# Splitting the first ternary weight matrix into two column halves, and moving the final threshold count on the tensor and scalar engines

A Trainium2 kernel in raw Bass, reviewed for correctness before it was run.

## The reference

~~~python
import numpy as np
import jax
import jax.numpy as jnp
def _softmax(x, axis=-1):
    return jax.nn.softmax(x, axis=axis)
def _gelu(x):
    return jax.nn.gelu(x, approximate=True)
def _silu(x):
    return jax.nn.silu(x)
def _sigmoid(x):
    return jax.nn.sigmoid(x)
def _layernorm(x, axis=-1, eps=1e-05):
    m = jnp.mean(x, axis=axis, keepdims=True)
    v = jnp.var(x, axis=axis, keepdims=True)
    return (x - m) / jnp.sqrt(v + eps)
def _scatter_add(tgt, idx, src, axis=0):
    return tgt.at[idx].add(src)
def _segment_sum(src, seg, n):
    return jax.ops.segment_sum(src, seg, n)
kernel_name = 'mk_vit_tower_cls_d1_tok_img768_r4_0d3323'
def setup_inputs(seed: int=0):
    np.random.seed(seed)
    _w = jnp.asarray
    def _rec_inputs():
        import jax
        import jax.numpy as jnp
        _rk = jax.random.key(seed)
        x = -0.00016672 + 0.999947 * jax.random.normal(jax.random.fold_in(_rk, 1), (16, 128, 128, 3), jnp.float32)
        cls_tok = 0.02 * jax.random.normal(jax.random.fold_in(_rk, 5), (1, 1, 192), jnp.float32)
        return (x, cls_tok)
    x, cls_tok = _rec_inputs()
    def _L0_tok_setup():
        import jax, jax.numpy as jnp
        import numpy as np
        PATCH = 16
        D_MODEL = 192
        def _patchify(imgs, p):
            B, H, Wd, C = imgs.shape
            nh, nw = (H // p, Wd // p)
            x = imgs.reshape(B, nh, p, nw, p, C)
            x = x.transpose(0, 1, 3, 2, 4, 5)
            return x.reshape(B, nh * nw, p * p * C)
        key = jax.random.key(seed)
        k1, k2 = jax.random.split(key)
        B, H, W_, C = (64, 96, 96, 3)
        imgs = jax.random.normal(k1, (B, H, W_, C), dtype=jnp.float32)
        patch_dim = PATCH * PATCH * C
        W = jax.random.normal(k2, (patch_dim, D_MODEL), dtype=jnp.float32) * (1.0 / np.sqrt(patch_dim))
        b = jnp.zeros((D_MODEL,), dtype=jnp.float32)
        return {'imgs': imgs, 'W': W, 'b': b}
    _L0_tok_all = _L0_tok_setup()
    _L0_tok_in = {k: v for k, v in _L0_tok_all.items() if k in ('W', 'b')}
    del _L0_tok_all
    def _L0_attn_setup():
        import jax, jax.numpy as jnp
        import numpy as np
        B, N, D = (4, 2048, 192)
        H, DH = (12, 64)
        INNER = H * DH
        key = jax.random.key(seed)
        k0, k1, k2 = jax.random.split(key, 3)
        return {'x': jax.random.normal(k0, (B, N, D), dtype=jnp.float32), 'w_qkv': jax.random.normal(k1, (D, INNER), dtype=jnp.float32) * 0.02, 'temp': jnp.ones((H, 1), dtype=jnp.float32), 'w_out': jax.random.normal(k2, (INNER, D), dtype=jnp.float32) * 0.02, 'b_out': jnp.zeros((D,), dtype=jnp.float32)}
    _L0_attn_all = _L0_attn_setup()
    _L0_attn_in = {k: v for k, v in _L0_attn_all.items() if k in ('w_qkv', 'temp', 'w_out', 'b_out')}
    del _L0_attn_all
    def _L0_ffn_setup():
        import jax, jax.numpy as jnp
        import numpy as np
        def _layernorm(x, gamma, beta, eps=1e-05):
            mu = jnp.mean(x, axis=-1, keepdims=True)
            var = jnp.mean(jnp.square(x - mu), axis=-1, keepdims=True)
            return (x - mu) * jax.lax.rsqrt(var + eps) * gamma + beta
        def _sparse_ternary_linear(x, W, b, sparsity):
            absW = jnp.abs(W)
            scale = jnp.mean(absW)
            thresh = jnp.quantile(absW, sparsity)
            q = jnp.sign(W) * (absW > thresh).astype(W.dtype)
            return jnp.einsum('bnd,hd->bnh', x, q * scale) + b
        key = jax.random.key(seed)
        ks = jax.random.split(key, 8)
        B, N, D, H = (32, 256, 192, 768)
        return {'x': jax.random.normal(ks[0], (B, N, D), dtype=jnp.float32), 'ln1_g': jnp.ones((D,), jnp.float32), 'ln1_b': jnp.zeros((D,), jnp.float32), 'W1': jax.random.normal(ks[1], (H, D), dtype=jnp.float32) * 0.02, 'b1': jnp.zeros((H,), jnp.float32), 'ln2_g': jnp.ones((H,), jnp.float32), 'ln2_b': jnp.zeros((H,), jnp.float32), 'W2': jax.random.normal(ks[2], (D, H), dtype=jnp.float32) * 0.02, 'b2': jnp.zeros((D,), jnp.float32), 'sparsity': jnp.float32(0.5)}
    _L0_ffn_all = _L0_ffn_setup()
    _L0_ffn_in = {k: v for k, v in _L0_ffn_all.items() if k in ('ln1_g', 'ln1_b', 'W1', 'b1', 'ln2_g', 'ln2_b', 'W2', 'b2', 'sparsity')}
    del _L0_ffn_all
    return {'x': x, 'cls_tok': cls_tok, 'L0_tok_W': _L0_tok_in['W'], 'L0_tok_b': _L0_tok_in['b'], 'L0_attn_w_qkv': _L0_attn_in['w_qkv'], 'L0_attn_temp': _L0_attn_in['temp'], 'L0_attn_w_out': _L0_attn_in['w_out'], 'L0_attn_b_out': _L0_attn_in['b_out'], 'L0_ffn_ln1_g': _L0_ffn_in['ln1_g'], 'L0_ffn_ln1_b': _L0_ffn_in['ln1_b'], 'L0_ffn_W1': _L0_ffn_in['W1'], 'L0_ffn_b1': _L0_ffn_in['b1'], 'L0_ffn_ln2_g': _L0_ffn_in['ln2_g'], 'L0_ffn_ln2_b': _L0_ffn_in['ln2_b'], 'L0_ffn_W2': _L0_ffn_in['W2'], 'L0_ffn_b2': _L0_ffn_in['b2'], 'L0_ffn_sparsity': _L0_ffn_in['sparsity']}
def reference(x, cls_tok, L0_tok_W, L0_tok_b, L0_attn_w_qkv, L0_attn_temp, L0_attn_w_out, L0_attn_b_out, L0_ffn_ln1_g, L0_ffn_ln1_b, L0_ffn_W1, L0_ffn_b1, L0_ffn_ln2_g, L0_ffn_ln2_b, L0_ffn_W2, L0_ffn_b2, L0_ffn_sparsity):
    import jax
    import jax.numpy as jnp
    def _L0_tok_ref(imgs, W, b):
        import jax, jax.numpy as jnp
        import numpy as np
        PATCH = 16
        D_MODEL = 192
        def _patchify(imgs, p):
            B, H, Wd, C = imgs.shape
            nh, nw = (H // p, Wd // p)
            x = imgs.reshape(B, nh, p, nw, p, C)
            x = x.transpose(0, 1, 3, 2, 4, 5)
            return x.reshape(B, nh * nw, p * p * C)
        x = _patchify(imgs, PATCH)
        return jnp.einsum('bnd,de->bne', x, W) + b
    def _L0_attn_ref(x, w_qkv, temp, w_out, b_out):
        import jax, jax.numpy as jnp
        import numpy as np
        B, N, D = (4, 2048, 192)
        H, DH = (12, 64)
        INNER = H * DH
        b, n, _ = x.shape
        h = temp.shape[0]
        w = (x @ w_qkv).reshape(b, n, h, -1).transpose(0, 2, 1, 3)
        norm = jnp.sqrt(jnp.sum(w * w, axis=2, keepdims=True))
        w_normed = w / jnp.maximum(norm, 1e-12)
        logits = jnp.sum(w_normed * w_normed, axis=-1) * temp
        Pi = jax.nn.softmax(logits, axis=-1)
        Pi_norm = Pi / (jnp.sum(Pi, axis=-1, keepdims=True) + 1e-08)
        dots = jnp.einsum('bhn,bhnd->bhd', Pi_norm, w * w)[:, :, None, :]
        attn = 1.0 / (1.0 + dots)
        out = -(w * Pi[..., None]) * attn
        out = out.transpose(0, 2, 1, 3).reshape(b, n, -1)
        return out @ w_out + b_out
    def _L0_ffn_ref(x, ln1_g, ln1_b, W1, b1, ln2_g, ln2_b, W2, b2, sparsity):
        import jax, jax.numpy as jnp
        import numpy as np
        def _layernorm(x, gamma, beta, eps=1e-05):
            mu = jnp.mean(x, axis=-1, keepdims=True)
            var = jnp.mean(jnp.square(x - mu), axis=-1, keepdims=True)
            return (x - mu) * jax.lax.rsqrt(var + eps) * gamma + beta
        def _sparse_ternary_linear(x, W, b, sparsity):
            absW = jnp.abs(W)
            scale = jnp.mean(absW)
            thresh = jnp.quantile(absW, sparsity)
            q = jnp.sign(W) * (absW > thresh).astype(W.dtype)
            return jnp.einsum('bnd,hd->bnh', x, q * scale) + b
        h = _layernorm(x, ln1_g, ln1_b)
        h = _sparse_ternary_linear(h, W1, b1, sparsity)
        h = jax.nn.gelu(h)
        h = _layernorm(h, ln2_g, ln2_b)
        h = _sparse_ternary_linear(h, W2, b2, sparsity)
        return h
    h = _L0_tok_ref(x, L0_tok_W, L0_tok_b)
    h = jnp.concatenate([jnp.broadcast_to(cls_tok, (h.shape[0], 1, h.shape[2])), h], axis=1)
    h = h + _L0_attn_ref(_layernorm(h, axis=-1), L0_attn_w_qkv, L0_attn_temp, L0_attn_w_out, L0_attn_b_out)
    h = h + _L0_ffn_ref(_layernorm(h, axis=-1), L0_ffn_ln1_g, L0_ffn_ln1_b, L0_ffn_W1, L0_ffn_b1, L0_ffn_ln2_g, L0_ffn_ln2_b, L0_ffn_W2, L0_ffn_b2, L0_ffn_sparsity)
    return h
_drawn_inputs = setup_inputs
def setup_inputs(seed=0):
    import zlib
    import numpy as np
    out = dict(_drawn_inputs(seed))
    spreads = {'L0_tok_b': (0.0, 0.1),
     'L0_attn_temp': (1.0, 0.6),
     'L0_attn_b_out': (0.0, 0.1),
     'L0_ffn_ln1_g': (1.0, 0.2),
     'L0_ffn_ln1_b': (0.0, 0.296),
     'L0_ffn_b1': (0.0, 0.1),
     'L0_ffn_ln2_g': (1.0, 0.2),
     'L0_ffn_ln2_b': (0.0, 0.279),
     'L0_ffn_b2': (0.0, 0.1)}
    factors = {'cls_tok': 7.082, 'L0_attn_w_qkv': 8.0, 'L0_attn_w_out': 8.0}
    for name, (base, spread) in spreads.items():
        noise = np.random.default_rng([zlib.crc32(name.encode()), seed]).standard_normal(out[name].shape)
        drawn = base * np.exp(spread * noise) if base else spread * noise
        out[name] = jnp.asarray(drawn.astype(out[name].dtype))
    for name, factor in factors.items():
        out[name] = (out[name] * factor).astype(out[name].dtype)
    return out
~~~

## The kernel before

This version passed the check below.

Parts that the change does not touch are left out, as marked.

~~~python
from contextlib import ExitStack
import numpy as np
import concourse.bass as bass
from concourse import mybir
from concourse.alu_op_type import AluOpType as ALU
ACT = mybir.ActivationFunctionType
AX = mybir.AxisListType
F32 = mybir.dt.float32
BF16 = mybir.dt.bfloat16
I32 = mybir.dt.int32
F16 = mybir.dt.float16
U16 = mybir.dt.uint16
P = 128
BATCH = 16
PATCHES = 64
SEQ = PATCHES + 1
D = 192
HALF = D // 2
HID = 768
C = HID // P
HEADS = 12
IPT = P // PATCHES
TILES = BATCH // IPT
EPS = 1e-5
N_W = HID * D
WCOLS = N_W // P
HI_ROUNDS = 15
LO_ROUNDS = 16
ROUNDS = HI_ROUNDS + LO_ROUNDS
FOLD = SEQ // 2
BIG = 3.0e38
LIFT = 2.0 ** 127
ROUND_MAGIC = 1.5 * 2.0 ** 23
MCH = WCOLS // P
ONES_CH = 2
ONES_COLS = ONES_CH * P
EARLY = 2
ATTN_PLAN = [(0, 1, 2, 3), (0, 2, 3), (0, 1, 2, 3), (0, 1, 2, 3), (0, 1, 2, 3), (0, 1)]
assert EARLY + TILES + sum(map(len, ATTN_PLAN)) == ROUNDS and len(ATTN_PLAN) == TILES - 2
LAST_ROUNDS = len(ATTN_PLAN) - 1
PROJECT_0 = 2
CLS_WITH = 3
# ... lines 43 to 45 left out
def vit_block(nc, x_t, cls_tok, tok_w, rows3, w_qkv, temp_cols, w_out, ln1_gb, w1_flat, w1_t, b1,
              ln2_gb, w2_t, sparsity, head_cols, rows_ident, out):
    ctx = ExitStack()
    with ctx:
        def sb(name, shape, dt=F32):
            return ctx.enter_context(nc.sbuf_tensor(name, shape, dt))
        def pb(name, shape, dt=F32):
            return ctx.enter_context(nc.psum_tensor(name, shape, dt))
        def sem(name):
            return ctx.enter_context(nc.semaphore(name))
# ... lines 56 to 231 left out
        low_step = sem("low_step")
        select_step = sem("select_step")
        next_ready = sem("next_ready")
        next_all = sem("next_all")
        thresh_ready = sem("thresh_ready")
        tern_step = sem("tern_step")
        scale_ready = sem("scale_ready")
        gb_ready = sem("gb_ready")
# ... lines 240 to 242 left out
        rows_ready = sem("rows_ready")
        N_ATTN = 3
        N_FFN = 4
        CLS = TILES
        JOBS = [(t, 0, P) for t in range(TILES)]
        JOBS.insert(CLS_WITH + 1, (CLS, P, BATCH))
        NJ = len(JOBS)
        starts = [EARLY + TILES + sum(map(len, ATTN_PLAN[:i])) for i in range(len(ATTN_PLAN))]
        rounds_of = {i: {place: starts[i] + k for k, place in enumerate(places)}
                     for i, places in enumerate(ATTN_PLAN)}
        block = ctx.enter_context(nc.Block())
        def job(i):
            t, col, n = JOBS[i]
            return t, CLS_WITH if t == CLS else t, col, n, h1c[:] if t == CLS else h1[:, t, :]
        def last_job(t):
            return t + 2 if t >= CLS_WITH else t + 1
        def width(t):
            return P + BATCH if t == CLS_WITH else P
        def stores_before(i, j):
            return sum(1 if t == CLS else IPT for t, _, _ in JOBS[i:j:2])
        @block.sync
        def _(sp):
            sp.dma_start(x_sb[:, 0], x_t[0]).then_inc(x_in[0], 16)
            sp.dma_start(flat[0], w1_flat).then_inc(flat_in[0], 16)
            sp.dma_start(x_sb[:, 1], x_t[1]).then_inc(x_in[1], 16)
            sp.dma_start(h0c[:], cls_tok.partition_broadcast(BATCH)).then_inc(row_in, 16)
            sp.dma_start(rows3_sb[:], rows3.partition_broadcast(P)).then_inc(row_in, 16)
            for t in range(2, TILES):
                sp.dma_start(x_sb[:, t], x_t[t]).then_inc(x_in[t], 16)
                if t == 3:
                    sp.dma_start(wqkv_sb[:], w_qkv).then_inc(wqkv_in, 16)
            sp.dma_start(wout_sb[:], w_out).then_inc(attn_in, 16)
            sp.dma_start(w1t_sb[:], w1_t).then_inc(ffn_in, 16)
            sp.dma_start(w1q[HALF:HALF + 1, 1, :], b1).then_inc(ffn_in, 16)
            sp.dma_start(ln1gb_sb[:], ln1_gb).then_inc(ffn_in, 16)
            sp.dma_start(ln2gb_sb[:], ln2_gb).then_inc(ffn_in, 16)
            for i, (t, _, n) in enumerate(JOBS):
                sp.wait_ge(fin_step, 2 * (i + 1))
# ... lines 281 to 288 left out
        def turn_bank(f):
            return ps_t if f % 2 == 0 else ps_b[:, 0, :]
        def embed_bank(t):
            return (ps_o, ps_b[:, 1, :], ps_l)[t % 3]
        def ffn_turn_bank(j):
            return ps_c if j % 2 == 0 else ps_l
        def hidden_bank(j):
            return ps_w if j % 2 == 0 else ps_b
        def contract_bank(j):
            return ps_t if j % 2 == 0 else ps_o
        def cands(r):
            return r + 1 if r < HI_ROUNDS else r + 2
        @block.tensor
        def _(pe):
            def count(r, both=False):
                pe.wait_ge(mask_ready, r + 1)
                for m in range(2):
                    chunks = MCH if both or m == 0 else ONES_CH
                    for k in range(chunks):
                        last = nc.tensor.matmul(cnt_part[:, m:m + 1], cmask[:, m, k * P:(k + 1) * P],
                                                twos_bf[:, both:both + 1], start=(k == 0), stop=(k == chunks - 1))
                last.then_inc(part_done, 1)
            def total(r, both=False):
                pe.wait_ge(part_copied, r + 1)
                if not both:
                    nc.tensor.matmul(cnt_all, ones_bf[:], half_n[:], start=True, stop=False)
                    nc.tensor.matmul(cnt_all, ones_bf[:], part[:, 0:2], start=False, stop=False)
                    last = nc.tensor.matmul(cnt_all, ones_bf[:], part[:, 2:4], start=False, stop=True)
                else:
                    last = nc.tensor.matmul(cnt_all, ones_bf[:], part[:, 0:4:3], start=True, stop=True)
                last.then_inc(count_done, 1)
            def embed(t, ks):
# ... lines 321 to 332 left out
            def turn_hn(f):
# ... lines 334 to 337 left out
                for k in range(2):
                    last = nc.tensor.transpose(turn_bank(f)[0:HALF, k * P:k * P + n],
                                               hn[0:n, f % 2, k * HALF:(k + 1) * HALF], ident[0:n, 0:n])
                last.then_inc(hn_turned, 1)
            def project(t, cs):
# ... lines 343 to 371 left out
            def spread(t, cs):
# ... lines 373 to 379 left out
                for c in cs:
                    last = nc.tensor.matmul(ps_b[:, c // 3, (c % 3) * 2 * (SEQ + 1):(c % 3 + 1) * 2 * (SEQ + 1)],
                                            hrows_sb[:, c, :], pi[:, :, :].rearrange("h b n -> h (b n)"),
                                            start=True, stop=True)
                if cs[-1] == C - 1:
                    last.then_inc(spread_done, 1)
            def combine(t, cs):
                if cs[0] == 0:
                    pe.wait_ge(oT_ready, t + 1)
                    if t == 0:
                        pe.wait_ge(attn_in, 16 * N_ATTN)
                    if t >= 1:
                        pe.wait_ge(h1_ready, t)
                for c in cs:
                    last = nc.tensor.matmul(ps_o[:, 0:D], oT[:, t % 2, c, :], wout_sb[:, c, :],
                                            start=(c == 0), stop=(c == C - 1))
                if cs[-1] == C - 1:
                    last.then_inc(out_done, 1)
            def combine_cls():
                pe.wait_ge(ocls_ready, TILES)
                pe.wait_ge(h1_ready, TILES)
                for c in range(C):
                    last = nc.tensor.matmul(ps_o[0:BATCH, 0:D], ocls[:, c, :], wout_sb[:, c, :],
                                            start=(c == 0), stop=(c == C - 1))
                last.then_inc(out_done, 1)
            def beta_row():
                pe.wait_ge(tern_step, 4)
                pe.wait_ge(bet_ready, 1)
                for c in range(C):
                    nc.tensor.matmul(ps_t[:, 0:D], bet_b[:, c, :], w2q[:, c, :], start=(c == 0), stop=(c == C - 1))
            def column_sums():
                pe.wait_ge(w2g_ready, C)
                for c in range(C):
                    last = nc.tensor.matmul(ps_t[:, D:2 * D], ones[:], w2g[:, c, 0:D],
                                            start=(c == 0), stop=(c == C - 1))
                last.then_inc(rows_done, 1)
            def turn_yn(t):
                pe.wait_ge(yn_ready, t + 1)
                if t == 0:
                    pe.wait_ge(gb_ready, 2)
                if t == 1:
                    pe.wait_ge(exp_done, 2 * TILES)
                if t >= 2:
                    pe.wait_ge(yT_ready, 2 * (t - 1))
                if t == CLS_WITH:
                    pe.wait_ge(ync_ready, 1)
                bank = ffn_turn_bank(t)
                for k in range(2):
                    at = 128 + k * width(t)
                    last = nc.tensor.transpose(bank[0:HALF, at:at + P], yn[:, t % 2, k * HALF:(k + 1) * HALF], ident)
                    if t == CLS_WITH:
                        last = nc.tensor.transpose(bank[0:HALF, at + P:at + P + BATCH],
                                                   ync[:, k * HALF:(k + 1) * HALF], ident[0:BATCH, 0:BATCH])
                last.then_inc(yn_turned, 1)
            def hidden(t):
                n = width(t)
                pe.wait_ge(yT_ready, 2 * (t + 1))
                if t == 0:
                    pe.wait_ge(tern_step, 2)
                    pe.wait_ge(w_copied, TILES)
                if t == 1:
                    pe.wait_ge(inv_sum_ready, TILES)
                if t >= 2:
                    pe.wait_ge(gl_ready, t - 1)
                for c in range(C):
                    for k in range(2):
                        last = nc.tensor.matmul(hidden_bank(t)[:, c // 3, (c % 3) * n:(c % 3 + 1) * n],
                                                w1q[0:HALF + k, k, c * P:(c + 1) * P], yT[0:HALF + k, t % 2, k, 0:n],
                                                start=(k == 0), stop=(k == 1))
                last.then_inc(hid_done, 1)
            def contract(i):
                _, ht, at, n, _ = job(i)
                dst = contract_bank(i)
                pe.wait_ge(gl_ready, ht + 1)
                if i >= 2:
                    pe.wait_ge(fin_step, 2 * (i - 1))
                if i == 0:
                    pe.wait_ge(rows_ready, 2)
                if i == 1:
                    pe.wait_ge(h1_ready, TILES + 1)
                for c in range(C):
                    nc.tensor.matmul(dst[0:n, 0:D + 1], gl[:, ht % 2, c, at:at + n], w2g[:, c, :],
                                     start=(c == 0), stop=(c == C - 1))
                pe.wait_ge(gsum_ready, ht + 1)
                nc.tensor.matmul(dst[0:n, D + 1:D + 2], gsum[:, ht % 2, at:at + n], ones[:, 0:1],
                                 start=True, stop=True).then_inc(ffn_done, 1)
            pe.wait_ge(ones_set, 4)
            embed(0, range(C))
            for r in range(EARLY):
                count(r)
                embed(1, range(3 * r, 3 * r + 3))
                total(r)
            pe.wait_ge(consts_in, 16)
            for t in range(TILES):
# ... lines 474 to 479 left out
                elif t == TILES - 1:
                    project(1, range(0, 4))
                count(EARLY + t)
                turn_hn(t)
                total(EARLY + t)
            logits(0)
            project(1, range(4, C))
            turn_hn(TILES)
            for s in range(TILES):
                rr = rounds_of.get(s, {})
                ahead = s + 1 < TILES
                if s == 1:
                    pe.wait_ge(abs_done, 2)
                    pe.wait_ge(mask_ready, rr[0] + 1)
                    nc.tensor.matmul(asum_all, ones[:], asum[:], start=True, stop=True)
                if 0 in rr:
                    count(rr[0])
                if 2 <= s < TILES - 1:
                    project(s + 1, range(1, 2))
                if 0 in rr:
                    total(rr[0])
                if 1 <= s < TILES - 1:
                    project(s + 1, range(1 if s == 1 else 2, 5))
                if s == LAST_ROUNDS + 1:
                    count(ROUNDS, both=True)
                if 1 in rr:
                    count(rr[1])
                if 1 <= s < TILES - 1:
                    project(s + 1, range(5, C))
                if s == LAST_ROUNDS + 1:
                    total(ROUNDS, both=True)
                if 1 in rr:
                    total(rr[1])
                early = 3 if rr else C
                if s >= 2:
                    combine(s - 2, range(0, early))
                if not ahead:
                    turn_yn(0)
                at = C - 1 if s == 1 else 1
                spread(s, range(0, at))
                if 2 in rr:
                    count(rr[2])
                spread(s, range(at, at + 1))
                if 2 in rr:
                    total(rr[2])
                if at + 1 < C:
                    spread(s, range(at + 1, C))
                if s >= 2 and rr:
                    combine(s - 2, range(3, 4))
                if 3 in rr:
                    count(rr[3])
                if s >= 2 and rr:
                    combine(s - 2, range(4, 5))
                if 3 in rr:
                    total(rr[3])
                if s >= 2 and rr:
                    combine(s - 2, range(5, C))
                if ahead:
                    logits(s + 1)
                if s + 2 < TILES:
                    project(s + 2, range(0, 1))
            hidden(0)
            turn_yn(1)
            combine(TILES - 2, range(C))
# ... lines 544 to 560 left out
        def _(act):
# ... lines 562 to 578 left out
            def copy_hT(f):
                act.wait_ge(hn_turned, f + 1)
                src = turn_bank(f)[0:HALF, 0:2 * P].rearrange("p (k n) -> p k n", k=2)
                if f == 0:
                    nc.scalar.copy(hT_all[:, :, P:P + 1], src[:, :, 0:1]).then_inc(hT_ready, 1)
# ... lines 584 to 586 left out
            def w_parts(t):
# ... lines 588 to 593 left out
                else:
                    yield (ps_w[:, :, 0:3 * P].rearrange("p k (j n) -> p k j n", n=PATCHES),
                           lambda buf: buf[:, t % 2, :, :, 0:PATCHES])
            def square_w(t):
                act.wait_ge(w_done, t + 1)
                if t >= 2:
# ... lines 600 to 624 left out
            def take_yT(t):
# ... lines 626 to 631 left out
                for k in range(2):
                    nc.scalar.activation(yT[0:HALF, t % 2, k, 0:n], ffn_turn_bank(t)[0:HALF, 128 + k * n:128 + (k + 1) * n],
                                         ACT.Identity, scale=gb1_s[:, 0, k:k + 1], bias=gb1_s[:, 1, k:k + 1])\
                        .then_inc(yT_ready, 1)
            def gelu(t):
                n = width(t)
                act.wait_ge(hid_done, t + 1)
                if t >= 2:
                    act.wait_ge(ffn_done, last_job(t - 2))
                src = hidden_bank(t)[:, :, 0:3 * n].rearrange("p k (c n) -> p k c n", n=n)
                dst = gl[:, t % 2, :, 0:n].rearrange("p (k c) n -> p k c n", k=2)
                nc.scalar.activation(dst, src, ACT.Gelu_apprx_tanh).then_inc(gl_ready, 1)
                act.wait_ge(gl_ready, t + 1)
                if t >= 2:
                    act.wait_ge(gsum_ready, t - 1)
                nc.scalar.activation(glsq[:, t % 2, :, 0:n], gl[:, t % 2, :, 0:n], ACT.Square).then_inc(glsq_ready, 1)
            def gamma_w2():
                act.wait_ge(gb_ready, 2)
                act.wait_ge(tern_step, 4)
                for c in range(C):
                    nc.scalar.activation(w2g[:, c, 0:D], w2q[:, c, :], ACT.Copy, scale=gb2_s[:, 0, c:c + 1])\
                        .then_inc(w2g_ready, 1)
            def lift_hi(m):
                act.wait_ge(halves_ready, m + 1)
                nc.scalar.activation(hi_value[:, m, :], hi16[:, m, :], ACT.Copy, scale=65536.0).then_inc(hi_value_ready, 1)
            def magnitudes(m):
                nc.scalar.activation(absw[:, m, :], flat[m], ACT.Abs, accum_out=asum[:, m:m + 1]).then_inc(abs_done, 1)
            for r in range(EARLY):
                lift_hi(r)
                signs_of(r)
                copy_part(r)
            act.wait_ge(flat_in[0], 16)
            magnitudes(0)
            for t in range(TILES):
                r = EARLY + t
                signs_of(r)
                copy_part(r)
# ... lines 669 to 672 left out
                if t == PROJECT_0 + 2:
                    act.wait_ge(w_done, 1)
                    nc.scalar.copy(wcls[:], ps_w[:, :, 0:3 * (P + 1)].rearrange("p k (c n) -> p k c n", n=P + 1)
                                   [:, :, :, P]).then_inc(wcls_copied, 1)
                    square_w(0)
                    copy_w(0)
            for s in range(TILES):
                rr = rounds_of.get(s, {})
                ahead = s + 1 < TILES
                if 0 in rr:
                    signs_of(rr[0])
                if s == 0:
                    copy_hT(TILES)
                exps(s)
                if 0 in rr:
                    copy_part(rr[0])
                scale_pi(s)
                if 1 in rr:
                    signs_of(rr[1])
                    copy_part(rr[1])
                if s == LAST_ROUNDS + 1:
                    copy_part(ROUNDS)
                if ahead:
                    square_w(s + 1)
                if 2 in rr:
                    signs_of(rr[2])
                    copy_part(rr[2])
                if ahead:
                    copy_w(s + 1)
                if 3 in rr:
                    signs_of(rr[3])
                    copy_part(rr[3])
            act.wait_ge(memsets, 3)
            take_yT(0)
            spread_beta()
            take_yT(1)
            gelu(0)
            gamma_w2()
            for t in range(1, TILES):
                if t + 1 < TILES:
                    take_yT(t + 1)
                gelu(t)
        @block.gpsimd
        def _(pool):
            def rstd_front(f):
# ... lines 718 to 720 left out
                if f >= 2:
                    pool.wait_ge(hn_ready, f - 1)
                nc.gpsimd.tensor_scalar(rs0[0:n, i, 0:1], mv0[0:n, i, 1:2], EPS, None, ALU.add).then_inc(rs0_step, 1)
                pool.wait_ge(rs0_step, 2 * f + 1)
                nc.gpsimd.tensor_tensor(rs0[0:n, i, 1:2], rs0[0:n, i, 0:1], neg_half[0:n, :], ALU.pow)\
# ... lines 726 to 779 left out
            def moments(i):
# ... lines 781 to 787 left out
                pool.wait_ge(ms_step, 5 * i + 1)
                nc.gpsimd.tensor_tensor(ms[0:n, b, 1:2], mom[0:n, b, 1:2], ms[0:n, b, 0:1], ALU.subtract)\
                    .then_inc(ms_step, 1)
                pool.wait_ge(ms_step, 5 * i + 2)
# ... lines 792 to 835 left out
        def _(dve):
# ... lines 837 to 842 left out
            nc.vector.memset(part[:, 2:3], 0.0)
            nc.vector.memset(yT[HALF:HALF + 1, :, 1, :], 1.0).then_inc(memsets, 1)
            nc.vector.memset(cand_off[:, 0:1], 0.5)
            nc.vector.memset(cand_off[:, 1:2], 0.0)
# ... lines 847 to 877 left out
            def masks(r):
# ... lines 879 to 883 left out
                nc.vector.tensor_scalar(cmask[:, 1, 0:ONES_COLS], keys[:, 1, 0:ONES_COLS], cand[:, 1:2], None,
                                        ALU.is_lt).then_inc(mask_ready, 1)
                set_base(r)
            def set_base(r):
                nc.vector.tensor_scalar(base[:, r % 2, :], cand[:], step(r) / 2, None, ALU.subtract).then_inc(base_ready, 1)
            def test(r):
                dve.wait_ge(count_done, r + 1)
# ... lines 891 to 896 left out
            def next_masks(r):
# ... lines 898 to 901 left out
                elif r + 1 < ROUNDS:
# ... lines 903 to 905 left out
                    nc.vector.tensor_scalar(cmask[:, 1, 0:ONES_COLS], keys[:, 1, 0:ONES_COLS], rise[:, 1:2],
                                            base[:, r % 2, 1:2], ALU.subtract, ALU.is_lt).then_inc(mask_ready, 1)
                    dve.wait_ge(cand_ready, cands(r + 1))
                    set_base(r + 1)
            def low_keys():
                nc.vector.tensor_tensor(hi_f[:], cand[:], cand_off[:], ALU.subtract).then_inc(low_step, 1)
                dve.wait_ge(low_step, 1)
                nc.vector.tensor_scalar(hi_top[:], hi_f[:], 65536.0, None, ALU.mult).then_inc(low_step, 1)
                dve.wait_ge(low_step, 2)
                dve.wait_ge(hi_value_ready, 2)
                for m in range(2):
                    v = flat[m].bitcast(U16).rearrange("p (n e) -> p n e", e=2)
                    nc.vector.scalar_tensor_tensor(wide[:, m, :], hi_value[:, m, :], hi_top[:, m:m + 1], v[:, :, 0],
                                                   ALU.subtract, ALU.add).then_inc(low_step, 1)
                for m in range(2):
                    dve.wait_ge(low_step, 3 + m)
# ... lines 922 to 938 left out
            def norm_front(f):
# ... lines 940 to 945 left out
                nc.vector.tensor_scalar(hn[0:n, i, :], src, mv0[0:n, i, 0:1], rs0[0:n, i, 1:2],
                                        ALU.subtract, ALU.mult).then_inc(hn_ready, 1)
            def temp_cols_in():
                dve.wait_ge(attn_in, 16 * N_ATTN)
# ... lines 950 to 956 left out
            def guard_norms(t):
                dve.wait_ge(norm_step, 3 * t + 1)
                nc.vector.tensor_scalar(inv[:, 0, :], n2[:], 1e-24, None, ALU.max).then_inc(norm_step, 1)
            def invert_norms(t):
                dve.wait_ge(norm_step, 3 * t + 2)
# ... lines 962 to 972 left out
            def row_max(t):
                dve.wait_ge(logits_done, t + 1)
                nc.vector.tensor_reduce(nmx[:], ps_l[:, 0:IPT * SEQ].rearrange("p (b n) -> p b n", n=SEQ),
                                        AX.X, ALU.max, negate=True).then_inc(nmx_ready, 1)
            def soft_scale(t):
                dve.wait_ge(exp_done, 2 * (t + 1))
                nc.vector.reciprocal(rsm[:], sm[:]).then_inc(rsm_ready, 1)
            def sum_guard(t):
                dve.wait_ge(pi_scaled, 2 * (t + 1))
                nc.vector.tensor_scalar(sp[:, 1, :], sp[:, 0, :], 1e-8, None, ALU.add).then_inc(sp_ready, 1)
            def invert_sum(t):
                dve.wait_ge(sp_ready, t + 1)
# ... lines 985 to 1026 left out
            def sel_op(ins):
                done[0] += 1
                ins.then_inc(select_step, 1)
                dve.wait_ge(select_step, done[0])
            def lower_statistic():
                dve.wait_ge(cand_ready, ROUNDS + 2)
                sel_op(nc.vector.tensor_tensor(bits[:, 0, :], cand[:], cand_off[:], ALU.subtract))
                sel_op(nc.vector.tensor_copy(bits[:, 1, :], hi_f[:]))
                sel_op(nc.vector.tensor_scalar(bits[:, 2, :], bits[:, 1, :], 16, None, ALU.logical_shift_left))
                sel_op(nc.vector.tensor_tensor(bits[:, 3, :], bits[:, 2, :], bits[:, 0, :], ALU.bitwise_or))
            def low_masks():
                dve.wait_ge(abs_done, 2)
                dve.wait_ge(part_done, ROUNDS)
                for m in range(2):
                    last = nc.vector.tensor_scalar(cmask[:, m, :], absw[:, m, :], s_lo[:, m:m + 1], LIFT,
                                                   ALU.is_le, ALU.mult)
                last.then_inc(mask_ready, 1)
            def smallest_above(m):
                dve.wait_ge(mask_ready, ROUNDS + 1)
                nc.vector.tensor_tensor_reduce(out=wide[:, m, :], in0=cmask[:, m, :], in1=absw[:, m, :],
                                               scale=1.0, scalar=BIG, op0=ALU.add, op1=ALU.min,
                                               accum_out=sel[:, 0, m:m + 1]).then_inc(select_step, 1)
            def negate_next():
                dve.wait_ge(select_step, 6)
                nc.vector.tensor_scalar(sel[:, 1, :], sel[:, 0, :], -1.0, None, ALU.mult).then_inc(next_ready, 1)
            def compare_counts():
                dve.wait_ge(count_done, ROUNDS + 1)
                nc.vector.tensor_scalar(sel[:, 3, :], cnt_all, 0.5, col(5), ALU.mult, ALU.is_gt).then_inc(select_step, 1)
            def choose_low():
                dve.wait_ge(select_step, 7)
                nc.vector.tensor_tensor(sel[:, 4, :], sel[:, 3, :], s_lo, ALU.mult).then_inc(select_step, 1)
                nc.vector.tensor_scalar(sel[:, 5, :], sel[:, 3, :], 1.0, None, ALU.subtract).then_inc(select_step, 1)
                nc.vector.tensor_scalar(sel[:, 8, :], s_lo, col(6), None, ALU.mult).then_inc(select_step, 1)
            def choose_next():
                dve.wait_ge(next_all, 1)
                dve.wait_ge(select_step, 9)
                nc.vector.tensor_tensor(sel[:, 6, :], sel[:, 5, :], sel[:, 2, :], ALU.mult).then_inc(select_step, 1)
            def take_chosen():
                dve.wait_ge(select_step, 11)
                nc.vector.tensor_tensor(sel[:, 7, :], sel[:, 4, :], sel[:, 6, :], ALU.add).then_inc(select_step, 1)
            def weigh_chosen():
                dve.wait_ge(select_step, 12)
                nc.vector.tensor_scalar(sel[:, 9, :], sel[:, 7, :], col(3), None, ALU.mult).then_inc(select_step, 1)
            def threshold():
                dve.wait_ge(select_step, 13)
                nc.vector.tensor_tensor(sel[:, 10, :], sel[:, 8, :], sel[:, 9, :], ALU.add).then_inc(select_step, 1)
            def negative_threshold():
                dve.wait_ge(select_step, 14)
                nc.vector.tensor_scalar(sel[:, 11, :], sel[:, 10, :], -1.0, None, ALU.mult).then_inc(select_step, 1)
            def above(m, n=P):
                return sel[0:n, 10, m:m + 1]
            def below(m, n=P):
                return sel[0:n, 11, m:m + 1]
            def negatives_1():
                dve.wait_ge(ffn_in, 16 * N_FFN)
                dve.wait_ge(select_step, 15)
                nc.vector.tensor_scalar(w1neg[:], w1t_sb[:], below(0, HALF), None, ALU.is_lt).then_inc(tern_step, 1)
            def ternary_1():
                dve.wait_ge(tern_step, 1)
                nc.vector.scalar_tensor_tensor(w1q[0:HALF], w1t_sb[:], above(0, HALF), w1neg[:],
                                               ALU.is_gt, ALU.subtract).then_inc(tern_step, 1)
            def ternary_2():
                nc.vector.tensor_scalar(w2neg, w2f_sb[:], below(1), None, ALU.is_lt).then_inc(tern_step, 1)
                dve.wait_ge(tern_step, 3)
                nc.vector.scalar_tensor_tensor(w2q, w2f_sb[:], above(1), w2neg,
                                               ALU.is_gt, ALU.subtract).then_inc(tern_step, 1)
            def scale_gb():
                dve.wait_ge(scale_ready, 1)
                dve.wait_ge(ffn_in, 16 * N_FFN)
                nc.vector.tensor_scalar(gb1_s[:], ln1gb_sb[:], w_scale[0:HALF, 0:1], None, ALU.mult)\
                    .then_inc(gb_ready, 1)
                nc.vector.tensor_scalar(gb2_s[:], ln2gb_sb[:], w_scale[:, 1:2], None, ALU.mult).then_inc(gb_ready, 1)
            def common_rows():
                dve.wait_ge(rows_done, 1)
                nc.vector.tensor_tensor(crow[:], ps_t[:, 0:D], b2_sb, ALU.add).then_inc(rows_ready, 1)
                nc.vector.tensor_scalar(cg[:], ps_t[:, D:2 * D], -1.0, None, ALU.mult).then_inc(rows_ready, 1)
            def norm_mid(t):
                src, dst, n = (h1c[:], ync[:], BATCH) if t == CLS else (h1[:, t, :], yn[:, t % 2, :], P)
                dve.wait_ge(rs1_step, 2 * t + 2)
                if 2 <= t < TILES:
                    dve.wait_ge(yn_turned, t - 1)
                nc.vector.tensor_scalar(dst, src, mv1[0:n, t, 0:1], rs1[0:n, t, 1:2], ALU.subtract, ALU.mult)\
                    .then_inc(ync_ready if t == CLS else yn_ready, 1)
            def sum_squares(t):
# ... lines 1111 to 1116 left out
            def take_moments(i):
                n = job(i)[3]
                dve.wait_ge(ffn_done, i + 1)
                if i >= 2:
                    dve.wait_ge(ms_step, 5 * (i - 1))
                nc.vector.tensor_scalar(mom[0:n, i % 2, :], contract_bank(i)[0:n, D:D + 2], 1.0 / HID, None, ALU.mult)\
                    .then_inc(mom_ready, 1)
            def finish(i):
# ... lines 1125 to 1145 left out
            for t in range(TILES):
# ... lines 1147 to 1161 left out
                if t == PROJECT_0 + 3:
                    norms(0)
            for s in range(LAST_ROUNDS + 1):
                rr = rounds_of[s]
                before = rounds_of.get(s - 1, {})
                if 3 in before:
                    test(before[3])
                    next_cand(before[3])
                    next_masks(before[3])
                if s >= 1 and 3 not in before:
                    weigh(s - 1)
                row_max(s)
# ... lines 1174 to 1179 left out
                if s == 1:
                    nc.vector.tensor_scalar(w_scale[:], asum_all, 1.0 / N_W, None, ALU.mult).then_inc(scale_ready, 1)
                    sum_guard(s)
                    invert_sum(s)
# ... lines 1184 to 1208 left out
                if s >= 1:
                    sum_dots(s - 1)
                    if s == LAST_ROUNDS:
                        lower_statistic()
                        row_max(s + 1)
# ... lines 1214 to 1234 left out
            stats_mid(s - 2)
            compare_counts()
            row_max(s + 1)
            aggr_mid(s - 2)
            choose_low()
            weigh(s)
            norm_mid(0)
            soft_scale(s + 1)
            choose_next()
            take_out(s - 1)
            take_chosen()
            stats_mid(s - 1)
            weigh_chosen()
            sum_guard(s + 1)
            threshold()
            invert_sum(s + 1)
            negative_threshold()
            aggr_mid(s - 1)
            negatives_1()
            ternary_1()
            sum_dots(s)
            norm_mid(1)
            invert_att(s)
            ternary_2()
            weigh(s + 1)
            norm_mid(2)
            take_out(s)
            stats_mid(s)
            aggr_mid(s)
            sum_dots(s + 1)
            invert_att(s + 1)
            common_rows()
            take_out(s + 1)
            stats_mid(s + 1)
            aggr_mid(s + 1)
            sum_squares(0)
            take_out(CLS)
            stats_mid(CLS)
# ... lines 1273 to 1284 left out
def kernel(x, cls_tok, L0_tok_W, L0_tok_b, L0_attn_w_qkv, L0_attn_temp, L0_attn_w_out, L0_attn_b_out, L0_ffn_ln1_g,
# ... lines 1286 to 1288 left out
    def chunks(a, rows):
        a = np.asarray(a)
        return a.reshape(a.shape[0] // rows, rows, -1).transpose(1, 0, 2)
    img = np.asarray(x).reshape(BATCH, 8, 16, 8, 16, 3).transpose(2, 4, 5, 0, 1, 3).reshape(C, P, TILES, P)
    head_cols = np.zeros((P, C, 32), np.float32)
# ... lines 1294 to 1300 left out
    ins = {
# ... lines 1302 to 1304 left out
        "rows3": np.stack([np.asarray(a) for a in (L0_tok_b, L0_attn_b_out, L0_ffn_b2)]),
        "w_qkv": chunks(L0_attn_w_qkv, HALF),
        "temp_cols": temp_cols,
        "w_out": chunks(L0_attn_w_out, P),
        "ln1_gb": np.stack([np.asarray(a).reshape(2, HALF).T for a in (L0_ffn_ln1_g, L0_ffn_ln1_b)], axis=1),
        "w1_flat": np.asarray(L0_ffn_W1).reshape(P, WCOLS),
        "w1_t": chunks(np.asarray(L0_ffn_W1).T, HALF),
        "b1": np.asarray(L0_ffn_b1).reshape(1, HID),
        "ln2_gb": np.stack([np.asarray(a).reshape(C, P).T for a in (L0_ffn_ln2_g, L0_ffn_ln2_b)], axis=1),
        "w2_t": chunks(np.asarray(L0_ffn_W2).T, P),
        "sparsity": np.asarray(L0_ffn_sparsity).reshape(1),
        "head_cols": head_cols,
        "rows_ident": np.concatenate([head_rows, np.eye(P, dtype=np.float32)[:, None, :]], axis=1),
    }
    nc = _bacc.Bacc("TRN2", target_bir_lowering=False, num_devices=1)
    arrays, args = {}, {}
    for name, a in ins.items():
        a = np.ascontiguousarray(a)
        arrays[f"in_{name}"] = a
        args[name] = nc.dram_tensor(f"in_{name}", a.shape, mybir.dt.from_np(a.dtype), kind="ExternalInput").ap()
    out = nc.dram_tensor("out_0", (BATCH, SEQ, D), F32, kind="ExternalOutput").ap()
    vit_block(nc, out=out, **args)
    r = _run(nc, [arrays], core_ids=[0])
    return r.results[0]["out_0"]
~~~

## The change

The first FFN layer's ternary weights are now built in two halves of 384 hidden columns. The first three hidden chunks can then start as soon as half of `w1q` is ready. The last selection count, `count(ROUNDS, both=True)`, and its `total` move later in the tensor engine's stream at step 6, behind the projection and the output combine. On the scalar engine `square_w(s + 1)` now precedes `copy_part(ROUNDS)`, so attention work does not queue behind the statistic. Waits on `tern_step` are renumbered for the two extra increments.

~~~diff
--- before.py
+++ after.py
@@ -257,8 +257,10 @@
         def last_job(t):
             return t + 2 if t >= CLS_WITH else t + 1
         def width(t):
             return P + BATCH if t == CLS_WITH else P
+        def hid_half(i):
+            return slice(i * HID // 2, (i + 1) * HID // 2)
         def stores_before(i, j):
             return sum(1 if t == CLS else IPT for t, _, _ in JOBS[i:j:2])
         @block.sync
         def _(sp):
@@ -402,9 +404,9 @@
                     last = nc.tensor.matmul(ps_o[0:BATCH, 0:D], ocls[:, c, :], wout_sb[:, c, :],
                                             start=(c == 0), stop=(c == C - 1))
                 last.then_inc(out_done, 1)
             def beta_row():
-                pe.wait_ge(tern_step, 4)
+                pe.wait_ge(tern_step, 6)
                 pe.wait_ge(bet_ready, 1)
                 for c in range(C):
                     nc.tensor.matmul(ps_t[:, 0:D], bet_b[:, c, :], w2q[:, c, :], start=(c == 0), stop=(c == C - 1))
             def column_sums():
@@ -441,8 +443,10 @@
                     pe.wait_ge(inv_sum_ready, TILES)
                 if t >= 2:
                     pe.wait_ge(gl_ready, t - 1)
                 for c in range(C):
+                    if t == 0 and c == C // 2:
+                        pe.wait_ge(tern_step, 4)
                     for k in range(2):
                         last = nc.tensor.matmul(hidden_bank(t)[:, c // 3, (c % 3) * n:(c % 3 + 1) * n],
                                                 w1q[0:HALF + k, k, c * P:(c + 1) * P], yT[0:HALF + k, t % 2, k, 0:n],
                                                 start=(k == 0), stop=(k == 1))
@@ -499,21 +503,19 @@
                 if 0 in rr:
                     total(rr[0])
                 if 1 <= s < TILES - 1:
                     project(s + 1, range(1 if s == 1 else 2, 5))
-                if s == LAST_ROUNDS + 1:
-                    count(ROUNDS, both=True)
                 if 1 in rr:
                     count(rr[1])
                 if 1 <= s < TILES - 1:
                     project(s + 1, range(5, C))
-                if s == LAST_ROUNDS + 1:
-                    total(ROUNDS, both=True)
                 if 1 in rr:
                     total(rr[1])
                 early = 3 if rr else C
                 if s >= 2:
                     combine(s - 2, range(0, early))
+                if s == LAST_ROUNDS + 1:
+                    count(ROUNDS, both=True)
                 if not ahead:
                     turn_yn(0)
                 at = C - 1 if s == 1 else 1
                 spread(s, range(0, at))
@@ -521,8 +523,10 @@
                     count(rr[2])
                 spread(s, range(at, at + 1))
                 if 2 in rr:
                     total(rr[2])
+                if s == LAST_ROUNDS + 1:
+                    total(ROUNDS, both=True)
                 if at + 1 < C:
                     spread(s, range(at + 1, C))
                 if s >= 2 and rr:
                     combine(s - 2, range(3, 4))
@@ -646,9 +650,9 @@
                     act.wait_ge(gsum_ready, t - 1)
                 nc.scalar.activation(glsq[:, t % 2, :, 0:n], gl[:, t % 2, :, 0:n], ACT.Square).then_inc(glsq_ready, 1)
             def gamma_w2():
                 act.wait_ge(gb_ready, 2)
-                act.wait_ge(tern_step, 4)
+                act.wait_ge(tern_step, 6)
                 for c in range(C):
                     nc.scalar.activation(w2g[:, c, 0:D], w2q[:, c, :], ACT.Copy, scale=gb2_s[:, 0, c:c + 1])\
                         .then_inc(w2g_ready, 1)
             def lift_hi(m):
@@ -689,12 +693,12 @@
                 scale_pi(s)
                 if 1 in rr:
                     signs_of(rr[1])
                     copy_part(rr[1])
+                if ahead:
+                    square_w(s + 1)
                 if s == LAST_ROUNDS + 1:
                     copy_part(ROUNDS)
-                if ahead:
-                    square_w(s + 1)
                 if 2 in rr:
                     signs_of(rr[2])
                     copy_part(rr[2])
                 if ahead:
@@ -1076,19 +1080,23 @@
             def above(m, n=P):
                 return sel[0:n, 10, m:m + 1]
             def below(m, n=P):
                 return sel[0:n, 11, m:m + 1]
-            def negatives_1():
-                dve.wait_ge(ffn_in, 16 * N_FFN)
-                dve.wait_ge(select_step, 15)
-                nc.vector.tensor_scalar(w1neg[:], w1t_sb[:], below(0, HALF), None, ALU.is_lt).then_inc(tern_step, 1)
-            def ternary_1():
-                dve.wait_ge(tern_step, 1)
-                nc.vector.scalar_tensor_tensor(w1q[0:HALF], w1t_sb[:], above(0, HALF), w1neg[:],
-                                               ALU.is_gt, ALU.subtract).then_inc(tern_step, 1)
+            def negatives_1(half):
+                if half == 0:
+                    dve.wait_ge(ffn_in, 16 * N_FFN)
+                    dve.wait_ge(select_step, 15)
+                cols = hid_half(half)
+                nc.vector.tensor_scalar(w1neg[:, :, cols], w1t_sb[:, :, cols], below(0, HALF), None, ALU.is_lt)\
+                    .then_inc(tern_step, 1)
+            def ternary_1(half):
+                dve.wait_ge(tern_step, 2 * half + 1)
+                cols = hid_half(half)
+                nc.vector.scalar_tensor_tensor(w1q[0:HALF, :, cols], w1t_sb[:, :, cols], above(0, HALF),
+                                               w1neg[:, :, cols], ALU.is_gt, ALU.subtract).then_inc(tern_step, 1)
             def ternary_2():
                 nc.vector.tensor_scalar(w2neg, w2f_sb[:], below(1), None, ALU.is_lt).then_inc(tern_step, 1)
-                dve.wait_ge(tern_step, 3)
+                dve.wait_ge(tern_step, 5)
                 nc.vector.scalar_tensor_tensor(w2q, w2f_sb[:], above(1), w2neg,
                                                ALU.is_gt, ALU.subtract).then_inc(tern_step, 1)
             def scale_gb():
                 dve.wait_ge(scale_ready, 1)
@@ -1249,10 +1257,11 @@
             threshold()
             invert_sum(s + 1)
             negative_threshold()
             aggr_mid(s - 1)
-            negatives_1()
-            ternary_1()
+            for half in range(2):
+                negatives_1(half)
+                ternary_1(half)
             sum_dots(s)
             norm_mid(1)
             invert_att(s)
             ternary_2()
~~~

## The check

The check is the build for the chip, then a run in the instruction-level simulator with its race detector on. The run must end, and the outputs must be finite and agree with the reference within bounds. The ways it can end:

A. it passes
B. a data race: two accesses to the same memory (SBUF, PSUM or DRAM) that nothing orders, a PSUM bank conflict among them
C. a semaphore race: a wait that different increments can meet, or an increment or clear that is not ordered with a wait and can change what the wait sees
D. deadlock or hang: instructions wait on each other for ever, whether the build finds the cycle, the simulator stops, or the run times out
E. NaN or inf turns up in an output or on the way
F. wrong values: finite, but they differ from the reference by more than the check allows
G. a read of memory that was never written or still holds another tile's data, or an access out of bounds
H. the build refuses the kernel: no space, an operand or instruction that the hardware rules do not allow, or a check of the builder such as low-precision accumulation
I. the chip stops the program with an error

## The review, before the run

**`tern_step` counts.** All increments come from the vector engine, in this order:
- `negatives_1(0)` gives 1 and `ternary_1(0)` gives 2.
- `negatives_1(1)` gives 3 and `ternary_1(1)` gives 4.
- The two instructions of `ternary_2` give 5 and 6.

`ternary_1(half)` waits `2 * half + 1`, so 1 and 3. `ternary_2` waits 5. `beta_row` and `gamma_w2` read `w2q` and now wait 6. `hidden(0)` waits 2, then 4 at `c == C // 2`. Every visible wait matches. With a single in-order incrementing engine, no wait can be met by a different set of increments. A stale wait in an omitted line is the remaining risk, but omitted lines use the old numbering only if they were overlooked.

**`w1q` halves.** `hid_half(0)` is 0:384 and `hid_half(1)` is 384:768. Chunks c = 0..2 read columns 0..383 and c = 3..5 read 384..767, so the boundary falls exactly at c = 3. The tensor engine may read half 0 while the vector engine writes half 1. The bytes are disjoint within each k plane, although the strided write's overall span covers k = 1, columns 0..383. A detector using bounding spans would object. However, `copy_hT` already writes strided `hT_all[:, :, ...]` columns, apparently while projections read other columns, and that version passed. The wait falls between closed accumulation groups. Later `hidden(t)` calls follow on the same engine. The bias row `w1q[HALF:HALF + 1, 1, :]` is covered by `ffn_in`, which `negatives_1(0)` waits for.

**`w1neg`.** Half 1 is written while half 0 may still be read, in disjoint columns. Each read waits for its own write. Shapes are [96, 2, 384] on all tensor operands, and all start at partition 0.

**Deadlock at s = 6.** `rr` is empty there, so `early` is `C`.
- The tensor engine now runs: rest of `project(7)`, `combine(4)`, `count(31)`, `spread(6)` chunks 0 and 1, `total(31)`, `spread(6)` chunks 2..5, `logits(7)`.
- The scalar engine runs: `exps(6)`, `scale_pi(6)`, `square_w(7)`, `copy_part(31)`, `copy_w(7)`.
- The vector engine waits for the total in `compare_counts`. Tile-6 `weigh`, `sum_dots` and `invert_att`, tile-5 `take_out` and later items are visible after it, and so are `aggr_mid(4)` and `norm_mid(0)`.
- `combine(4)` needs `oT_ready` 5 and `h1_ready` 4, which come from earlier tiles. `stats_mid(4)` already stands before `compare_counts`, so `combine(4)` was always needed by then.
- `spread(6)` needs tile-6 probabilities and `ps_b` released by tile 5. `soft_scale(6)` and `weigh(5)` must lie before `compare_counts`, since only `soft_scale(s + 1)`, `weigh(s)` and `weigh(s + 1)` follow it.
- `square_w(7)` needs `project(7)`, which now precedes the count entirely.
- `low_masks` needs `part_done` 31, reached at s = 5. No cycle is found.

**PSUM.** The counts appear to own the low columns of `ps_c`; `turn_yn` starts at column 128. `combine` uses `ps_o` and `spread` uses `ps_b`, so neither disturbs `cnt_part` between count and total. `turn_yn(0)` writes `ps_c` at s = 7 after `yn_ready`. `norm_mid(0)` raises that after `compare_counts` has read `cnt_all`. The count's own accumulation groups stay contiguous.

**Orderings lost by the move.** `w_done` 8 and `out_done` 5 used to imply that the final count had read `cmask`. What follows them before `compare_counts` includes `smallest_above`, which reads `cmask` and writes `wide`. No visible writer of `cmask` appears before the explicit `count_done` wait. `part` is still handed over by `part_copied`.

**Semaphore order of the moved calls.** `part_done`, `part_copied`, `count_done`, `out_done`, `spread_done` and `w_done` each keep their increment sequence.

**Numerics.** The elementwise operations and the matmul order within each output are the same.

**Least trusted place:** the omitted waits in `spread` and `square_w`, together with the omitted vector lines just before `compare_counts`. A wait there on tile-6 work would close a cycle.

A 90%, B 3%, C 1%, D 3%, E 0.5%, F 1%, G 0.5%, H 0.8%, I 0.2%

Forecast: A

## The result

The version passed the check.

## Which parts matter

Each of these was run through the same check:

- the change without its part at lines 406 to 445 (from `pe.wait_ge(tern_step, 4)`) of the kernel before: failed with a data race ("RaceCondition: Single-core race (core 0) / WRITE(w1q) without proper synchronization with prior op READ(w1q) which is PE instruction #805, but this WRITE is only synchronized with PE instructions through #790. / Prior Instruction I-1067 :  PE Matmult out=[dt.float32@ps_w_set+512:[[1024, 128], [1, 128]]] in=[dt.float32@yT_set:[[576, 96], [1, 128]], dt.float32@w1q_set+384:[[1536, 96], [1, 128]]] start_tensor_calc=True stop_tensor_calc=False tile_size=(128, 128) tile_position=(0, 0) ")
- the change without its part at lines 650 to 696 (from `act.wait_ge(tern_step, 4)`) of the kernel before: failed with a data race ("RaceCondition: Single-core race (core 0) / READ(w2_work) without proper synchronization with prior op WRITE(w2_work) which is DVE instruction #366, but this READ is only synchronized with DVE instructions through #363. / Prior Instruction I-2751 : DVE TensorScalarPtr wait:S[tern_step]>=5 out=[dt.float32@w2_work_set:[[2304, 128], [1, 1152]]] in=[dt.float32@w2f_sb_set:[[1152, 128], [1, 1152]], dt.float32@sel_set+21:[[24, 128], [1, 1]], dt.float32@w2_work_set+1152:[[2304, 128], [1, 1152]]] op0=AluOpType.is_gt reverse0=False op1=AluOpType.subtract reverse1=F")
- the change without its part at lines 1080 to 1254 (from `def negatives_1():`) of the kernel before: deadlocked ("DeadlockException: Deadlock detected! / simulate(): machine quiescent with 17 timeline(s) still parked — deadlock: /   core 0 I-1105: parked on SemWait { wait: SyncWait { sync_type: semaphore, id: 187, ant_name: Some("tern_step"), wait_mode: sem_ge_imm, wait_value: Some(6), wait_reg: None }, receive_overhead_ns: 12 }")

## Why

The change has two risks: renumbering `tern_step`, and moving the last statistic at step 6. Runs with a part left out bear on the first. For the tensor engine's part of the second there is only the pass.

**`w1q`, half 1 against `hidden(0)`.** `ternary_1(1)` writes columns 384..767 and raises the count to 4. Chunks 3..5 read those columns. `if t == 0 and c == C // 2:` places `pe.wait_ge(tern_step, 4)` before chunk 3, and 3 × 128 = 384 = `HID // 2`.

With this part and the new wait in `beta_row` left out, the run failed on WRITE(w1q). The named read is `w1q_set+384` into `ps_w_set+512` with `start_tensor_calc=True`. That is c = 3, k = 0, the first read past the boundary. `hidden(0)` is the only call whose wait was removed. Placing the wait one chunk later would leave the same read exposed (not run).

**Half 0 read while half 1 is written.** No printed wait makes `ternary_1(1)` follow the reads of chunks 0..2. The two touch disjoint bytes, although the strided write's outer span covers the k = 1 reads. In the run above, the chunk 3 read came before the write, so the earlier chunks had been read by then too. The full version was accepted, which fits a detector that compares the bytes touched rather than outer spans.

**`w2q` against its readers.** The count now reaches 6 only at the second instruction of `ternary_2`. With `gamma_w2` back at 4, and `square_w` back behind `copy_part(ROUNDS)`, the run failed on READ(w2_work). The named writer waits for `tern_step` 5, writes offset 0 and reads offset 1152, so it is the instruction that makes `w2q` from `w2neg`. Four increments now mean only that `w1q` is complete. `beta_row` reads the same buffer and waits for the same 6. Its old value was not tested on its own: the run that had it stopped on `w1q`.

**Producer and waiters must agree.** With the vector part left out, the printed code raises `tern_step` four times, the last time in `ternary_2`. The scalar engine reaches `gamma_w2` after its tile loop and waits for 6. `beta_row` waits for 6 too. No printed line raises the count after `ternary_2`, so a waiter for 6 stays parked for ever. The message shows wait value 6 and names no engine. Its id I-1105 lies shortly after I-1067, a tensor engine matmul of `hidden(0)` in the first run, which points to `beta_row`.

**`w1neg` and the chain of waits.** `dve.wait_ge(tern_step, 2 * half + 1)` gives 1 and 3, the counts raised by the two `negatives_1` calls. A wait of 1 for both halves would let half 1 read masks nothing had ordered (not run).

**The moved statistic.** At s = 6 the tensor engine finishes `project(7)` and `combine(4)` before `count(ROUNDS, both=True)`, and `total` follows `spread` of chunks 0 and 1. On the vector engine `stats_mid(4)` stands before `compare_counts`, and tile 6's printed work after it starts at `weigh(6)`. A wait ahead of `total` on the tensor engine, or ahead of `copy_part(ROUNDS)` on the scalar engine, that needed a vector line after `compare_counts` would close a cycle. The pass shows there is none.

In the second run the scalar engine got past its tile loop to `gamma_w2`, taking the named READ as that function's. So the old order of `square_w` and `copy_part` did not block progress that far. The tensor engine's move was never left out.

**Not settled:** the omitted waits in `spread`, `square_w` and `copy_part`, and whether either move saves time.

## On a chip

No run on a chip is shown, so real timing and any gain from the earlier start of `hidden(0)` stay open. The Trainium skill's PSUM page says a matmul that starts a group clears the written bits of its whole bank in the quadrants it writes. By the code, the new wait in `hidden` falls between finished groups, so the three chunks sharing a bank should keep their sums.

## The review in hindsight

The forecast was right. The deciding step was listing the six increments in engine order and setting each wait beside them, then matching `c == C // 2` to column 384. The runs with parts left out failed on exactly those counts: the read at column 384, the read of `w2q` after only 4, and the wait for 6 that four increments cannot meet.

One step was weaker than it looked. The doubt about "bounding spans" was closed by pointing to `copy_hT`, a different buffer with omitted lines, and with the word "apparently". The code supports only disjoint bytes; how the detector compares them was inferred, and the pass bears it out.

The least trusted place was the moved statistic. It held, but no run isolates the tensor engine's part of that move, so the reasoning on it rests on printed order and the pass. Its warning was also too broad: a wait in `spread` on a vector line after `compare_counts` would close a cycle, but a vector line before `compare_counts` that waits for tensor work issued after `total` would not do so by itself, unless `total` in turn needs something behind that line.

## What to carry to other kernels

When one producer step is split in two, list every increment of its semaphore in order and re-derive every wait on it, on all engines. A wait left too low became a race on the data of a later step, and a wait above the number of increments became a deadlock. When a consumer starts on the first part, put the second wait exactly where its index crosses the boundary, here chunk 3 at column 384.
